# A change to a kernel

A Trainium2 kernel in Tile for eight cores. Each change is traced through the code before it is run; then its result is given, and at the end why.

## The inputs

From the reference program:

~~~python
kernel_name = 'mk_adj_resnorm_d1_adj_r2_83be5f'
_drawn_inputs = setup_float32
def setup_float32(seed: int=0):
    np.random.seed(seed)
    _w = jnp.asarray
    def _rec_inputs():
        import jax
        import jax.numpy as jnp
        _gk = jax.random.key(0)
        x = -0.0005207 + 1.001 * jax.random.normal(jax.random.fold_in(_gk, 1), (4096, 256), jnp.float32)
        _a = jax.random.bernoulli(jax.random.fold_in(_gk, 2), 0.000488281, (4096, 4096))
        _af = _a.astype(jnp.float32)
        adj = _af
        return (x, adj)
    x, adj = _rec_inputs()
    def _L0_gnn_setup():
        import jax, jax.numpy as jnp
        import numpy as np
        N = 2048
        INPUT_DIM = 256
        KEY_DIM = 64
        OUT_DIM = 256
        N_HEADS = 8
        def _xavier_normal(key, shape, gain):
            fan_in, fan_out = (shape[-2], shape[-1])
            std = gain * (2.0 / (fan_in + fan_out)) ** 0.5
            return jax.random.normal(key, shape, dtype=jnp.float32) * std
        key = jax.random.key(0)
        kx, ka, kk, kq, kv, ko = jax.random.split(key, 6)
        gain = 2.0 ** 0.5
        node_matrix = jax.random.normal(kx, (N, INPUT_DIM), dtype=jnp.float32)
        adjacency_matrix = jax.random.randint(ka, (N, N), 0, 2).astype(jnp.float32)
        Wks = _xavier_normal(kk, (N_HEADS, INPUT_DIM, KEY_DIM), gain)
        Wqs = _xavier_normal(kq, (N_HEADS, INPUT_DIM, KEY_DIM), gain)
        Wvs = _xavier_normal(kv, (N_HEADS, INPUT_DIM, KEY_DIM), gain)
        Wo = _xavier_normal(ko, (N_HEADS, KEY_DIM, OUT_DIM), gain)
        return {'node_matrix': node_matrix, 'adjacency_matrix': adjacency_matrix, 'Wks': Wks, 'Wqs': Wqs, 'Wvs': Wvs, 'Wo': Wo}
    _L0_gnn_all = _L0_gnn_setup()
    _L0_gnn_in = {k: v for k, v in _L0_gnn_all.items() if k in ('Wks', 'Wqs', 'Wvs', 'Wo')}
    del _L0_gnn_all
    return {'x': x, 'adj': adj, 'L0_gnn_Wks': _L0_gnn_in['Wks'], 'L0_gnn_Wqs': _L0_gnn_in['Wqs'], 'L0_gnn_Wvs': _L0_gnn_in['Wvs'], 'L0_gnn_Wo': _L0_gnn_in['Wo']}
def setup_float32(seed=0):
    import zlib
    import numpy as np
    out = dict(_drawn_inputs(seed))
    spreads = {}
    factors = {}
    for name, (base, spread) in spreads.items():
        noise = np.random.default_rng([zlib.crc32(name.encode()), seed]).standard_normal(out[name].shape)
        drawn = base * np.exp(spread * noise) if base else spread * noise
        out[name] = jnp.asarray(drawn.astype(out[name].dtype))
    for name, factor in factors.items():
        out[name] = (out[name] * factor).astype(out[name].dtype)
    return out
def setup_inputs():
    return {k: jnp.asarray(v).astype(jnp.bfloat16) for k, v in setup_float32(0).items()}
~~~

## The kernel

This version passes the check below.

~~~python
import numpy as np
import concourse.bass as bass
import concourse.tile as tile
from concourse import mybir
from concourse.libnrt import PhysicalAddress, get_dma_mask_from_physical, logical_to_physical_core_id
F32 = mybir.dt.float32
BF = mybir.dt.bfloat16
F16 = mybir.dt.float16
I32 = mybir.dt.int32
U32 = mybir.dt.uint32
A = mybir.AluOpType
ACTF = mybir.ActivationFunctionType
AX = mybir.AxisListType
N = 4096
D = 256
H = 8
KD = 64
HK = 512
R = 512
T = 4
E = 384
EC = 3
NB = 16
W = 256
G = 4
S = 16
RAW0 = (127 + 8) * 256
EPS = 1e-5
def input_shard_spec():
    return {"adj": (("core_a", "core_b", "hbm"), None)}
def _consts(nc):
    import ml_dtypes
    bf = ml_dtypes.bfloat16
    c = {}
    eye = np.eye(128, dtype=np.float32)
    pk = np.stack([eye * (2.0 ** b * W) for b in range(NB)], axis=1)
    c["pk"] = pk.reshape(128, NB * 128).astype(bf)
    tri = np.triu(np.ones((128, 128), np.float32), 1)
    blk = np.zeros((128, 4, H), np.float32)
    for cc in range(4):
        for p in range(128):
            blk[p, cc, (cc * 128 + p) // KD] = 1.0
    c["cb"] = np.concatenate(
        [eye, tri, tri + eye, blk.reshape(128, 32), np.broadcast_to(np.arange(1, 129), (128, 128))], axis=1
    ).astype(bf)
    h = np.zeros((128, E + S + 1), np.float32)
    h[:, :E] = np.arange(E)
    h[:, E:E + S] = np.arange(S)
    h[:, E + S] = np.arange(128) + 1
    c["ch"] = h.astype(np.float16)
    f = np.zeros((128, EC), np.float32)
    for cc in range(EC):
        f[:, cc] = cc * 128 + np.arange(128)
    c["cf"] = f
    self_raw = np.zeros((8, 128, T), np.float32)
    for r in range(8):
        for t in range(T):
            self_raw[r, :, t] = RAW0 + r * R + t * 128 + np.arange(128)
    c["sr"] = self_raw
    io = np.zeros((2, W + 128), np.float32)
    io[0, :W] = np.arange(W)
    io[0, W:] = 1.0
    c["io"] = io[:1].astype(bf)
    return {k: nc.inline_tensor(np.ascontiguousarray(v), name="kc_" + k) for k, v in c.items()}
def kernel(tc, ins, outs):
    nc = tc.nc
    x, adj = ins["x"], ins["adj"]
    wk, wq, wv, wo = (ins["L0_gnn_" + n] for n in ("Wks", "Wqs", "Wvs", "Wo"))
    out = outs[0]
    cd = _consts(nc)
    pid = nc.partition_id()
    P = 128
    from contextlib import ExitStack
    with ExitStack() as es:
        cp = es.enter_context(tc.tile_pool(name="cp", bufs=1))
        sb = es.enter_context(tc.tile_pool(name="sb", bufs=2))
        ps = es.enter_context(tc.psum_pool(name="ps", bufs=4))
        ps1 = es.enter_context(tc.psum_pool(name="ps1", bufs=1))
        ps2 = es.enter_context(tc.psum_pool(name="ps2", bufs=2))
        pkw = cp.tile([P, NB, 128], BF, name="pkw")
        io = cp.tile([1, W + 128], BF, name="io")
        cb = cp.tile([P, 128 * 3 + 32 + 128], BF, name="cb")
        ch = cp.tile([P, E + S + 1], F16, name="ch")
        cf = cp.tile([P, EC], F32, name="cf")
        selfr = cp.tile([P, T], F32, name="selfr")
        xo = cp.tile([P, T, D], BF, name="xo")
        adjs = cp.tile([P, T, N], BF, name="adjs")
        wks = cp.tile([P, H, 2, KD], BF, name="wks")
        wqs = cp.tile([P, H, 2, KD], BF, name="wqs")
        wvs = cp.tile([P, H, 2, KD], BF, name="wvs")
        wos = cp.tile([P, 4, D], BF, name="wos")
        land = cp.tile([P, 8, T, D], BF, name="land")
        yn = cp.tile([P, T, D], BF, name="yn")
        nc.scalar.dma_start(pkw[:], cd["pk"][:, :].rearrange("p (b m) -> p b m", b=NB))
        nc.scalar.dma_start(io[:], cd["io"][:, :])
        for t in range(T):
            for hf in range(2):
                nc.sync.dma_start(adjs[:, t, hf * 2048:(hf + 1) * 2048],
                                  adj[t * 128:(t + 1) * 128, hf * 2048:(hf + 1) * 2048])
        nc.scalar.dma_start(cb[:], cd["cb"][:, :])
        nc.scalar.dma_start(ch[:], cd["ch"][:, :])
        nc.scalar.dma_start(cf[:], cd["cf"][:, :])
        nc.scalar.dma_start(selfr[:], cd["sr"][bass.ds(pid, 1), :, :].rearrange("o p t -> (o p) t"))
        nc.scalar.dma_start(xo[:], x[bass.ds(pid * R, R), :].rearrange("(t p) d -> p t d", p=128))
        for wt, wd in ((wqs, wq), (wks, wk), (wvs, wv)):
            nc.scalar.dma_start(wt[:], wd[:, :, :].rearrange("h (p c) k -> p h c k", c=2))
        nc.scalar.dma_start(wos[:], wo[:, :, :].rearrange("h k o -> (h k) o").rearrange("(c p) o -> p c o", p=128))
        ident = cb[:, 0:128]
        tri_s = cb[:, 128:256]
        tri_i = cb[:, 256:384]
        blk = cb[:, 384:416].rearrange("p (c h) -> p c h", c=4)
        iota_i = cb[:, 416:544]
        iota_e = ch[:, 0:E]
        iota_s = ch[:, E:E + S]
        pidx = ch[:, E + S:E + S + 1]
        wkr = cp.tile([P, 2, HK], BF, name="wkr")
        wvr = cp.tile([P, 2, HK], BF, name="wvr")
        for src, dst in ((wks, wkr), (wvs, wvr)):
            for c in range(2):
                nc.vector.tensor_copy(dst[:, c, :].rearrange("p (h k) -> p h k", h=H), src[:, :, c, :])
        def wl(wt, c, hc):
            return wt[:, c, hc * 128:(hc + 1) * 128]
        xT = cp.tile([P, 2, R], BF, name="xT")
        for t in range(T):
            pt = ps.tile([P, 2, 128], BF, name="pt", tag="mm")
            for c in range(2):
                nc.tensor.transpose(pt[:, c, :], xo[:, t, :].rearrange("p (d c) -> p c d", c=2)[:, c, :], ident)
            nc.scalar.copy(xT[:, :, t * 128:(t + 1) * 128], pt[:])
        Q = cp.tile([P, T, HK], BF, name="Q")
        for t in range(T):
            pq = ps.tile([P, HK], F32, name="pq", tag="mm")
            for c in range(2):
                nc.tensor.matmul(pq[:], xT[:, c, t * 128:(t + 1) * 128],
                                 wqs[:, :, c, :], start=(c == 0), stop=(c == 1))
            nc.scalar.copy(Q[:, t, :], pq[:])
        vT = cp.tile([P, 4, R], BF, name="vT")
        for hc in range(4):
            pv = ps.tile([P, R], F32, name="pv", tag="mm")
            for c in range(2):
                nc.tensor.matmul(pv[:], wl(wvr, c, hc), xT[:, c, :], start=(c == 0), stop=(c == 1))
            nc.scalar.copy(vT[:, hc, :], pv[:])
        Bx = cp.tile([P, T, D], F32, name="Bx")
        for t in range(T):
            pb = ps.tile([P, D], F32, name="pb", tag="mm")
            for hc in range(4):
                nc.tensor.matmul(pb[:], vT[:, hc, t * 128:(t + 1) * 128], wos[:, hc, :],
                                 start=(hc == 0), stop=(hc == 3))
            nc.vector.tensor_tensor(Bx[:, t, :], pb[:], xo[:, t, :], A.add)
        wv_all = cp.tile([P, T, G, 8], I32, name="wv_all")
        b3_all = cp.tile([P, T, G * 8], F32, name="b3_all")
        deg_all = cp.tile([P, T], F32, name="deg_all")
        for t in range(T):
            pk = ps1.tile([P, W], F32, name="pk", tag="pk")
            nc.tensor.matmul(pk[:], io[:, W:W + 128], io[:, 0:W], start=True, stop=False)
            for b in range(NB):
                nc.tensor.matmul(pk[:], pkw[:, b, :], adjs[:, t, b * W:(b + 1) * W], start=False, stop=(b == NB - 1))
            wv = wv_all[:, t]
            for g in range(G):
                nc.vector.max(wv[:, g, :], pk[:, g * 64:(g + 1) * 64])
            wvf = wv.rearrange("p g s -> p (g s)")
            nn = sb.tile([P, 32], I32, name="nn")
            nc.vector.tensor_single_scalar(nn[:], wvf, 255, A.bitwise_and)
            bits = sb.tile([P, 32], F32, name="bits")
            nc.vector.tensor_tensor(bits[:], wvf, nn[:], A.subtract)
            hh = sb.tile([P, 3, 32], I32, name="hh")
            b1 = sb.tile([P, 32], F32, name="b1")
            b2 = sb.tile([P, 32], F32, name="b2")
            chain = [bits[:], b1[:], b2[:], b3_all[:, t, :]]
            for l in range(3):
                nc.vector.tensor_single_scalar(hh[:, l, :], chain[l].bitcast(I32), 0x7F800000, A.bitwise_and)
                nc.vector.tensor_tensor(chain[l + 1], chain[l], hh[:, l, :].bitcast(F32), A.subtract)
            ee = sb.tile([P, 3, 32], I32, name="ee")
            nc.vector.tensor_single_scalar(ee[:], hh[:], 15, A.logical_shift_right)
            jr = sb.tile([P, 3, 32], F32, name="jr")
            nc.vector.tensor_tensor(jr[:], ee[:], nn[:].unsqueeze(1).to_broadcast([P, 3, 32]), A.add)
            jj = sb.tile([P, 96], F32, name="jj")
            jrf = jr[:].rearrange("p l s -> p (l s)")
            nc.vector.scalar_tensor_tensor(jj[:], jrf, selfr[:, t:t + 1], jrf, A.not_equal, A.mult)
            js = sb.tile([P, S], F32, name="js")
            nc.vector.max(js[:, 0:8], jj[:])
            jj2 = sb.tile([P, 96], F32, name="jj2")
            nc.vector.match_replace(jj2[:], js[:, 0:8], jj[:], 0.0)
            nc.vector.max(js[:, 8:16], jj2[:])
            vd = sb.tile([P, S], F32, name="vd")
            nc.vector.tensor_scalar(vd[:], js[:], float(RAW0) - 0.5, None, A.is_gt, A.add, accum_out=deg_all[:, t:t + 1])
            degb = sb.tile([P, 1], BF, name="degb")
            nc.vector.tensor_copy(degb[:], deg_all[:, t:t + 1])
            pe = ps2.tile([P, 2], F32, name="pe", tag="sm")
            nc.tensor.matmul(pe[:, 0:1], tri_s, degb[:], start=True, stop=True)
            nc.tensor.matmul(pe[:, 1:2], tri_i, degb[:], start=True, stop=True)
            be = sb.tile([P, 2], F32, name="be")
            nc.vector.tensor_copy(be[:], pe[:])
            oa = sb.tile([P, E], BF, name="oa")
            nc.vector.tensor_scalar(oa[:], iota_e, be[:, 1:2], None, A.is_ge)
            oh = sb.tile([P, E], BF, name="oh")
            nc.vector.scalar_tensor_tensor(oh[:], iota_e, be[:, 0:1], oa[:], A.is_ge, A.subtract)
            noh = sb.tile([P, E], BF, name="noh")
            nc.vector.tensor_scalar(noh[:], oh[:], -1.0, None, A.mult)
            r16 = sb.tile([P, S + 2], F16, name="r16")
            nc.vector.tensor_scalar(r16[:, 0:S], js[:], float(RAW0 + 2048), None, A.subtract)
            nc.vector.tensor_copy(r16[:, S:S + 1], be[:, 0:1])
            nc.vector.tensor_copy(r16[:, S + 1:S + 2], pidx)
            pa = ps2.tile([P, EC, S + 2], F32, name="pa", tag="sm")
            for c in range(EC):
                nc.tensor.matmul(pa[:, c, :], oh[:, c * 128:(c + 1) * 128], r16[:], start=True, stop=True)
            rank = sb.tile([P, EC], F32, name="rank")
            nc.vector.tensor_tensor(rank[:], cf[:], pa[:, :, S], A.subtract)
            ms = sb.tile([P, EC, S], F32, name="ms")
            nc.vector.tensor_tensor(ms[:], iota_s.unsqueeze(1).to_broadcast([P, EC, S]),
                                    rank[:].unsqueeze(2).to_broadcast([P, EC, S]), A.is_equal)
            mj = sb.tile([P, EC, S], F32, name="mj")
            nc.vector.tensor_tensor(mj[:], ms[:], pa[:, :, 0:S], A.mult)
            jc = sb.tile([P, EC], F32, name="jc")
            nc.vector.tensor_reduce(jc[:], mj[:], AX.X, A.add)
            ji = sb.tile([P, EC], I32, name="ji")
            nc.vector.tensor_scalar(ji[:], jc[:], 2048.0, None, A.add)
            rowe = sb.tile([P, EC], F32, name="rowe")
            nc.vector.tensor_copy(rowe[:], pa[:, :, S + 1])
            oht = sb.tile([P, EC, 128], BF, name="oht")
            for c in range(EC):
                nc.vector.tensor_scalar(oht[:, c, :], iota_i, rowe[:, c:c + 1], None, A.is_equal)
            xe = sb.tile([P, EC, D], BF, name="xe")
            for c in range(EC):
                nc.gpsimd.indirect_dma_start(
                    out=xe[:, c, :], out_offset=None, in_=x[:, :],
                    in_offset=bass.IndirectOffsetOnAxis(ap=ji[:, c:c + 1], axis=0))
            xd = sb.tile([P, 2, E], BF, name="xd")
            for k in range(2):
                px = ps.tile([P, E], F32, name="px", tag="mm")
                nc.tensor.matmul(px[:], xo[:, t, :].rearrange("p (d c) -> p c d", c=2)[:, k, :], noh[:],
                                 start=True, stop=False)
                for c in range(EC):
                    nc.tensor.matmul(px[:, c * 128:(c + 1) * 128],
                                     xe[:, c, :].rearrange("p (d c) -> p c d", c=2)[:, k, :], ident,
                                     start=False, stop=(c == EC - 1))
                nc.scalar.copy(xd[:, k, :], px[:])
            qe = sb.tile([P, 4, E], BF, name="qe")
            pr = sb.tile([P, 4, E], BF, name="pr")
            for hc in range(4):
                pq = ps.tile([P, E], F32, name="pqe", tag="mm")
                nc.tensor.matmul(pq[:], Q[:, t, hc * 128:(hc + 1) * 128], oh[:], start=True, stop=True)
                nc.scalar.copy(qe[:, hc, :], pq[:])
                pkd = ps.tile([P, E], F32, name="pkd", tag="mm")
                for c in range(2):
                    nc.tensor.matmul(pkd[:], wl(wkr, c, hc), xd[:, c, :], start=(c == 0), stop=(c == 1))
                nc.vector.tensor_tensor(pr[:, hc, :], pkd[:], qe[:, hc, :], A.mult)
            pz = ps2.tile([P, EC, H], F32, name="pz", tag="sm")
            for c in range(EC):
                for hc in range(4):
                    nc.tensor.matmul(pz[:, c, :], pr[:, hc, c * 128:(c + 1) * 128], blk[:, hc, :],
                                     start=(hc == 0), stop=(hc == 3))
            pe8 = sb.tile([P, EC, H], BF, name="pe8")
            nc.scalar.activation(pe8[:], pz[:], ACTF.Exp, scale=0.125)
            pagg = ps1.tile([P, HK], F32, name="pagg", tag="agg")
            pden = ps2.tile([P, H], F32, name="pden", tag="sm")
            for c in range(EC):
                pv = ps.tile([P, HK], F32, name="pve", tag="mm")
                for k in range(2):
                    nc.tensor.matmul(pv[:], xd[:, k, c * 128:(c + 1) * 128], wvr[:, k, :],
                                     start=(k == 0), stop=(k == 1))
                pw = sb.tile([P, H, KD], BF, name="pw")
                nc.vector.tensor_tensor(pw[:], pv[:].rearrange("p (h k) -> p h k", h=H),
                                        pe8[:, c, :].unsqueeze(2).to_broadcast([P, H, KD]), A.mult)
                nc.tensor.matmul(pagg[:], oht[:, c, :], pw[:].rearrange("p h k -> p (h k)"),
                                 start=(c == 0), stop=(c == EC - 1))
            for c in range(EC):
                nc.tensor.matmul(pden[:], oht[:, c, :], pe8[:, c, :], start=(c == 0), stop=(c == EC - 1))
            den = sb.tile([P, H], F32, name="den")
            nc.vector.tensor_scalar(den[:], pden[:], 1.0, None, A.add)
            rden = sb.tile([P, H], F32, name="rden")
            nc.vector.reciprocal(rden[:], den[:])
            at = sb.tile([P, H, KD], BF, name="at")
            nc.vector.tensor_tensor(at[:], pagg[:].rearrange("p (h k) -> p h k", h=H),
                                    rden[:].unsqueeze(2).to_broadcast([P, H, KD]), A.mult)
            pat = ps.tile([P, 4, 128], BF, name="pat", tag="mm")
            for hc in range(4):
                nc.tensor.transpose(pat[:, hc, :], at[:].rearrange("p h k -> p (h k)")[:, hc * 128:(hc + 1) * 128], ident)
            aT = sb.tile([P, 4, 128], BF, name="aT")
            nc.scalar.copy(aT[:], pat[:])
            py = ps.tile([P, D], F32, name="py", tag="mm")
            for hc in range(4):
                nc.tensor.matmul(py[:], aT[:, hc, :], wos[:, hc, :], start=(hc == 0), stop=(hc == 3))
            yy = sb.tile([P, D], F32, name="yy")
            nc.vector.tensor_tensor(yy[:], py[:], Bx[:, t, :], A.add)
            st = sb.tile([P, 6], F32, name="st")
            nc.vector.bn_stats(st[:], yy[:])
            mv = sb.tile([P, 2], F32, name="mv")
            nc.vector.bn_aggr(mv[:], st[:])
            vb = sb.tile([P, 1], F32, name="vb")
            nc.vector.tensor_scalar(vb[:], mv[:, 1:2], EPS, None, A.add)
            lv = sb.tile([P, 1], F32, name="lv")
            nc.scalar.activation(lv[:], vb[:], ACTF.Ln)
            rs = sb.tile([P, 1], F32, name="rs")
            nc.scalar.activation(rs[:], lv[:], ACTF.Exp, scale=-0.5)
            nc.vector.tensor_scalar(yn[:, t, :], yy[:], mv[:, 0:1], rs[:, 0:1], A.subtract, A.mult)
        with tc.collective(replica_groups=[list(range(8))], sems=1, shared_outs=[land[:]]) as cc:
            for arm in tc.SwitchCoreId([mybir.EngineType.Pool], n=256):
                r = arm.logical % 8
                tgt = logical_to_physical_core_id(arm.logical - r, arm.node_id_4 & 1, trn_type="TRN2")
                pa = PhysicalAddress.from_phys(tgt)
                cc.remote_dma(land[:, r], yn[:], remote_sem=cc.sems[0], pid=pa.pnc, routing_id=pa.rid,
                              dma_engine_mask=get_dma_mask_from_physical(arm.pa.phys, tgt))
            with tc.If(pid == 0):
                cc.wait_inc(cc.sems[0], 96, acquire=[land[:]])
                for r in range(8):
                    eng = nc.sync if r % 2 == 0 else nc.scalar
                    eng.dma_start(out[r * R:(r + 1) * R, :].rearrange("(t p) d -> p t d", p=128), land[:, r])
~~~

## The check

Each version is built for the chip and then run in the instruction-level simulator with its race detector on. The run must end, and the outputs must be finite and agree with the reference within bounds. A version can fail by a data race, a semaphore race, a deadlock, NaN or inf, wrong values, a read of memory that it has not written, or a refusal by the build. The simulator fills memory that was never written with NaN and refuses most reads of bytes that still belong to an earlier tile. Tile gives a tile its slot at its first write; tiles of one tag take their slots in the order in which the code first writes them, while other ready work may be reordered; a deadlock over slots is found when the kernel is built.

## Change 1, to the kernel above

~~~diff
--- before.py
+++ after.py
@@ -24,64 +24,57 @@
 W = 256
 G = 4
 S = 16
+NSM = 24
 RAW0 = (127 + 8) * 256
 EPS = 1e-5
 def input_shard_spec():
     return {"adj": (("core_a", "core_b", "hbm"), None)}
+CB_EYE, CB_TRI, CB_BLK, CB_II, CB_IO, CB_F16, CB_F32, CB_N = 0, 128, 256, 288, 416, 672, 1072, 1080
 def _consts(nc):
     import ml_dtypes
     bf = ml_dtypes.bfloat16
-    c = {}
+    cb = np.zeros((128, CB_N), dtype=bf)
     eye = np.eye(128, dtype=np.float32)
-    pk = np.stack([eye * (2.0 ** b * W) for b in range(NB)], axis=1)
-    c["pk"] = pk.reshape(128, NB * 128).astype(bf)
-    tri = np.triu(np.ones((128, 128), np.float32), 1)
+    cb[:, CB_EYE:CB_EYE + 128] = eye.astype(bf)
+    cb[:, CB_TRI:CB_TRI + 128] = (2.0 * np.triu(np.ones((128, 128), np.float32), 1) + eye).astype(bf)
     blk = np.zeros((128, 4, H), np.float32)
-    for cc in range(4):
+    for c in range(4):
         for p in range(128):
-            blk[p, cc, (cc * 128 + p) // KD] = 1.0
-    c["cb"] = np.concatenate(
-        [eye, tri, tri + eye, blk.reshape(128, 32), np.broadcast_to(np.arange(1, 129), (128, 128))], axis=1
-    ).astype(bf)
-    h = np.zeros((128, E + S + 1), np.float32)
-    h[:, :E] = np.arange(E)
-    h[:, E:E + S] = np.arange(S)
-    h[:, E + S] = np.arange(128) + 1
-    c["ch"] = h.astype(np.float16)
-    f = np.zeros((128, EC), np.float32)
-    for cc in range(EC):
-        f[:, cc] = cc * 128 + np.arange(128)
-    c["cf"] = f
-    self_raw = np.zeros((8, 128, T), np.float32)
+            blk[p, c, (c * 128 + p) // KD] = 1.0
+    cb[:, CB_BLK:CB_BLK + 32] = blk.reshape(128, 32).astype(bf)
+    cb[:, CB_II:CB_II + 128] = np.arange(1, 129).astype(bf)
+    cb[:, CB_IO:CB_IO + W] = np.arange(W).astype(bf)
+    f16 = np.zeros((128, 400), np.float16)
+    f16[:, :E] = 2 * np.arange(E) + 1
+    f16[:, E:E + S] = 2 * np.arange(S)
+    cb[:, CB_F16:CB_F16 + 400] = f16.view(bf)
+    f32 = np.zeros((128, 4), np.float32)
+    for c in range(EC):
+        f32[:, c] = 2 * (c * 128 + np.arange(128))
+    f32[:, 3] = np.arange(128) + 1
+    cb[:, CB_F32:CB_F32 + 8] = f32.view(bf)
+    sr = np.zeros((8, 128, T), np.float32)
     for r in range(8):
         for t in range(T):
-            self_raw[r, :, t] = RAW0 + r * R + t * 128 + np.arange(128)
-    c["sr"] = self_raw
-    io = np.zeros((2, W + 128), np.float32)
-    io[0, :W] = np.arange(W)
-    io[0, W:] = 1.0
-    c["io"] = io[:1].astype(bf)
-    return {k: nc.inline_tensor(np.ascontiguousarray(v), name="kc_" + k) for k, v in c.items()}
+            sr[r, :, t] = RAW0 + r * R + t * 128 + np.arange(128)
+    return nc.inline_tensor(cb, name="kc_cb"), nc.inline_tensor(sr, name="kc_sr")
 def kernel(tc, ins, outs):
     nc = tc.nc
     x, adj = ins["x"], ins["adj"]
     wk, wq, wv, wo = (ins["L0_gnn_" + n] for n in ("Wks", "Wqs", "Wvs", "Wo"))
     out = outs[0]
-    cd = _consts(nc)
+    cd, srd = _consts(nc)
     pid = nc.partition_id()
     P = 128
+    V = nc.vector
     from contextlib import ExitStack
     with ExitStack() as es:
         cp = es.enter_context(tc.tile_pool(name="cp", bufs=1))
+        eb = es.enter_context(tc.tile_pool(name="eb", bufs=4))
         sb = es.enter_context(tc.tile_pool(name="sb", bufs=2))
-        ps = es.enter_context(tc.psum_pool(name="ps", bufs=4))
+        psm = es.enter_context(tc.psum_pool(name="psm", bufs=5))
         ps1 = es.enter_context(tc.psum_pool(name="ps1", bufs=1))
-        ps2 = es.enter_context(tc.psum_pool(name="ps2", bufs=2))
-        pkw = cp.tile([P, NB, 128], BF, name="pkw")
-        io = cp.tile([1, W + 128], BF, name="io")
-        cb = cp.tile([P, 128 * 3 + 32 + 128], BF, name="cb")
-        ch = cp.tile([P, E + S + 1], F16, name="ch")
-        cf = cp.tile([P, EC], F32, name="cf")
+        cb = cp.tile([P, CB_N], BF, name="cb")
         selfr = cp.tile([P, T], F32, name="selfr")
         xo = cp.tile([P, T, D], BF, name="xo")
         adjs = cp.tile([P, T, N], BF, name="adjs")
@@ -89,145 +82,155 @@
         wqs = cp.tile([P, H, 2, KD], BF, name="wqs")
         wvs = cp.tile([P, H, 2, KD], BF, name="wvs")
         wos = cp.tile([P, 4, D], BF, name="wos")
-        land = cp.tile([P, 8, T, D], BF, name="land")
+        land = cp.tile([P, T, 8, D], BF, name="land")
         yn = cp.tile([P, T, D], BF, name="yn")
-        nc.scalar.dma_start(pkw[:], cd["pk"][:, :].rearrange("p (b m) -> p b m", b=NB))
-        nc.scalar.dma_start(io[:], cd["io"][:, :])
-        for t in range(T):
+        epst = cp.tile([P, 1], F32, name="epst")
+        def load_adj(t):
             for hf in range(2):
                 nc.sync.dma_start(adjs[:, t, hf * 2048:(hf + 1) * 2048],
                                   adj[t * 128:(t + 1) * 128, hf * 2048:(hf + 1) * 2048])
-        nc.scalar.dma_start(cb[:], cd["cb"][:, :])
-        nc.scalar.dma_start(ch[:], cd["ch"][:, :])
-        nc.scalar.dma_start(cf[:], cd["cf"][:, :])
-        nc.scalar.dma_start(selfr[:], cd["sr"][bass.ds(pid, 1), :, :].rearrange("o p t -> (o p) t"))
+        def load_w(wt, wd):
+            nc.scalar.dma_start(wt[:], wd[:, :, :].rearrange("h (p c) k -> p h c k", c=2))
+        nc.scalar.dma_start(cb[:], cd[:, :])
+        load_adj(0)
+        load_adj(1)
         nc.scalar.dma_start(xo[:], x[bass.ds(pid * R, R), :].rearrange("(t p) d -> p t d", p=128))
-        for wt, wd in ((wqs, wq), (wks, wk), (wvs, wv)):
-            nc.scalar.dma_start(wt[:], wd[:, :, :].rearrange("h (p c) k -> p h c k", c=2))
-        nc.scalar.dma_start(wos[:], wo[:, :, :].rearrange("h k o -> (h k) o").rearrange("(c p) o -> p c o", p=128))
-        ident = cb[:, 0:128]
-        tri_s = cb[:, 128:256]
-        tri_i = cb[:, 256:384]
-        blk = cb[:, 384:416].rearrange("p (c h) -> p c h", c=4)
-        iota_i = cb[:, 416:544]
-        iota_e = ch[:, 0:E]
-        iota_s = ch[:, E:E + S]
-        pidx = ch[:, E + S:E + S + 1]
+        nc.scalar.dma_start(selfr[:], srd[bass.ds(pid, 1), :, :].rearrange("o p t -> (o p) t"))
+        load_w(wqs, wq)
+        load_w(wks, wk)
+        load_adj(2)
+        load_adj(3)
+        load_w(wvs, wv)
+        for c in range(4):
+            nc.scalar.dma_start(wos[:, c, :], wo[:, 16 * c:16 * (c + 1), :].rearrange("h k o -> k h o"))
+        ident = cb[:, CB_EYE:CB_EYE + 128]
+        tri2 = cb[:, CB_TRI:CB_TRI + 128]
+        blk = cb[:, CB_BLK:CB_BLK + 32].rearrange("p (c h) -> p c h", c=4)
+        iota_i = cb[:, CB_II:CB_II + 128]
+        iota_w = cb[0:1, CB_IO:CB_IO + W]
+        iota_e2 = cb[:, CB_F16:CB_F16 + E].bitcast(F16)
+        iota_s2 = cb[:, CB_F16 + E:CB_F16 + E + S].bitcast(F16)
+        cf2 = cb[:, CB_F32:CB_F32 + 6].bitcast(F32)
+        pidx = cb[:, CB_F32 + 6:CB_F32 + 8].bitcast(F32)
+        V.memset(epst[:], EPS)
+        ones1 = cp.tile([1, 128], BF, name="ones1")
+        V.memset(ones1[:], 1.0)
+        pkw = cp.tile([P, NB, 128], BF, name="pkw")
+        for b in range(NB):
+            V.tensor_scalar(pkw[:, b, :], ident, float(2.0 ** b * W), None, A.mult)
+        nc.scalar.preload_act_table_set("natural_log_exp_and_others")
+        st_ = [dict() for _ in range(T)]
+        words = cp.tile([P, T, G * 8], F32, name="words")
+        res3 = cp.tile([P, T, 2, G * 8], I32, name="res3")
+        deg = cp.tile([P, T], BF, name="deg")
+        scnt = cp.tile([P, T], F32, name="scnt")
+        mj_all = cp.tile([P, T, EC, S + 1], F32, name="mj_all")
+        nc.gpsimd.memset(mj_all[:], 2048.0)
+        r16_all = cp.tile([P, T, S + 2], F16, name="r16_all")
+        def ext(t):
+            s = st_[t]
+            pk = ps1.tile([P, W], F32, name="pk", tag="pk")
+            nc.tensor.matmul(pk[:], ones1[:], iota_w, start=True, stop=False)
+            for b in range(NB):
+                nc.tensor.matmul(pk[:], pkw[:, b, :], adjs[:, t, b * W:(b + 1) * W], start=False, stop=(b == NB - 1))
+            wd = words[:, t]
+            for g in range(G):
+                V.max(wd[:, g * 8:(g + 1) * 8], pk[:, g * 64:(g + 1) * 64])
+            hh = eb.tile([P, 3, 32], I32, name="hh")
+            w1 = eb.tile([P, 32], F32, name="w1")
+            w2 = eb.tile([P, 32], F32, name="w2")
+            wi = eb.tile([P, 32], I32, name="wi")
+            nn = eb.tile([P, 32], I32, name="nn")
+            V.tensor_single_scalar(hh[:, 0, :], wd.bitcast(I32), 0x7F800000, A.bitwise_and)
+            V.tensor_copy(wi[:], wd)
+            V.tensor_tensor(w1[:], wd, hh[:, 0, :].bitcast(F32), A.subtract)
+            V.tensor_single_scalar(nn[:], wi[:], 255, A.bitwise_and)
+            V.tensor_single_scalar(hh[:, 1, :], w1[:].bitcast(I32), 0x7F800000, A.bitwise_and)
+            V.tensor_tensor(w2[:], w1[:], hh[:, 1, :].bitcast(F32), A.subtract)
+            V.tensor_single_scalar(hh[:, 2, :], w2[:].bitcast(I32), 0x7F800000, A.bitwise_and)
+            jr = eb.tile([P, 3, 32], I32, name="jr")
+            V.scalar_tensor_tensor(jr[:], hh[:], 15, nn[:].unsqueeze(1).to_broadcast([P, 3, 32]),
+                                   A.logical_shift_right, A.bitwise_or)
+            js = eb.tile([P, S], F32, name="js")
+            jf = jr[:].rearrange("p l s -> p (l s)")
+            V.max(js[:, 0:8], jf)
+            jj2 = eb.tile([P, 96], F32, name="jj2")
+            V.match_replace(jj2[:], js[:, 0:8], jf, 0.0)
+            V.max(js[:, 8:16], jj2[:])
+            vd = eb.tile([P, S], F32, name="vd")
+            V.tensor_scalar(vd[:], js[:], float(RAW0) - 0.5, None, A.is_gt, A.add, accum_out=deg[:, t:t + 1])
+            r16 = r16_all[:, t]
+            V.tensor_scalar(r16[:, 0:S], js[:], float(RAW0 + 2048), None, A.subtract)
+            pe = ps1.tile([P, 64], F32, name="pe", tag="sme")
+            nc.tensor.matmul(pe[:, 60:61], tri2, deg[:, t:t + 1], start=True, stop=True)
+            ab = eb.tile([P, E], F16, name="ab")
+            V.tensor_scalar(ab[:], iota_e2, pe[:, 60:61], 0.0, A.subtract, A.abs_max)
+            V.tensor_tensor(r16[:, S:S + 1], pe[:, 60:61], deg[:, t:t + 1], A.subtract)
+            oh = eb.tile([P, E], BF, name="oh")
+            V.tensor_scalar(oh[:], ab[:], deg[:, t:t + 1], None, A.is_lt)
+            pa = pe[:, 0:EC * (S + 2)].rearrange("p (c s) -> p c s", c=EC)
+            for c in range(EC):
+                nc.tensor.matmul(pa[:, c, :], oh[:, c * 128:(c + 1) * 128], r16, start=True, stop=True)
+            rank = eb.tile([P, EC], F32, name="rank")
+            V.tensor_tensor(rank[:], cf2, pa[:, :, S], A.subtract)
+            ms = eb.tile([P, EC, S], F32, name="ms")
+            V.tensor_tensor(ms[:], iota_s2.unsqueeze(1).to_broadcast([P, EC, S]),
+                            rank[:].unsqueeze(2).to_broadcast([P, EC, S]), A.is_equal)
+            V.tensor_tensor(mj_all[:, t, :, 0:S], ms[:], pa[:, :, 0:S], A.mult)
+            ji = eb.tile([P, EC], I32, name="ji")
+            V.tensor_reduce(ji[:], mj_all[:, t], AX.X, A.add)
+            rowe = eb.tile([P, EC], F32, name="rowe")
+            V.tensor_copy(rowe[:], pa[:, :, S + 1])
+            xe = eb.tile([P, EC, D], BF, name="xe")
+            for c in range(EC):
+                nc.gpsimd.indirect_dma_start(
+                    out=xe[:, c, :], out_offset=None, in_=x[:, :],
+                    in_offset=bass.IndirectOffsetOnAxis(ap=ji[:, c:c + 1], axis=0))
+            oht = eb.tile([P, EC, 128], BF, name="oht")
+            for c in range(EC):
+                nc.gpsimd.tensor_scalar(oht[:, c, :], iota_i, rowe[:, c:c + 1], None, A.is_equal)
+            sc = eb.tile([P, S], F32, name="sc")
+            V.tensor_scalar(sc[:], js[:], selfr[:, t:t + 1], None, A.is_equal, A.add, accum_out=scnt[:, t:t + 1])
+            s.update(oh=oh, xe=xe, oht=oht)
+        for t in range(T):
+            V.tensor_copy(r16_all[:, t, S + 1:S + 2], pidx)
+        for t in range(T):
+            ext(t)
         wkr = cp.tile([P, 2, HK], BF, name="wkr")
         wvr = cp.tile([P, 2, HK], BF, name="wvr")
-        for src, dst in ((wks, wkr), (wvs, wvr)):
-            for c in range(2):
-                nc.vector.tensor_copy(dst[:, c, :].rearrange("p (h k) -> p h k", h=H), src[:, :, c, :])
-        def wl(wt, c, hc):
-            return wt[:, c, hc * 128:(hc + 1) * 128]
+        for c in range(2):
+            V.tensor_copy(wkr[:, c, :].rearrange("p (h k) -> p h k", h=H), wks[:, :, c, :])
+        for c in range(2):
+            V.tensor_copy(wvr[:, c, :].rearrange("p (k h) -> p h k", h=H), wvs[:, :, c, :])
+        nxo = cp.tile([P, T, D], BF, name="nxo")
+        V.tensor_scalar(nxo[:], xo[:], -1.0, None, A.mult)
         xT = cp.tile([P, 2, R], BF, name="xT")
         for t in range(T):
-            pt = ps.tile([P, 2, 128], BF, name="pt", tag="mm")
+            pt = psm.tile([P, 2, 128], BF, name="pt", tag="mm")
             for c in range(2):
                 nc.tensor.transpose(pt[:, c, :], xo[:, t, :].rearrange("p (d c) -> p c d", c=2)[:, c, :], ident)
             nc.scalar.copy(xT[:, :, t * 128:(t + 1) * 128], pt[:])
         Q = cp.tile([P, T, HK], BF, name="Q")
         for t in range(T):
-            pq = ps.tile([P, HK], F32, name="pq", tag="mm")
+            pq = psm.tile([P, HK], F32, name="pq", tag="mm")
             for c in range(2):
                 nc.tensor.matmul(pq[:], xT[:, c, t * 128:(t + 1) * 128],
                                  wqs[:, :, c, :], start=(c == 0), stop=(c == 1))
             nc.scalar.copy(Q[:, t, :], pq[:])
         vT = cp.tile([P, 4, R], BF, name="vT")
-        for hc in range(4):
-            pv = ps.tile([P, R], F32, name="pv", tag="mm")
-            for c in range(2):
-                nc.tensor.matmul(pv[:], wl(wvr, c, hc), xT[:, c, :], start=(c == 0), stop=(c == 1))
-            nc.scalar.copy(vT[:, hc, :], pv[:])
-        Bx = cp.tile([P, T, D], F32, name="Bx")
-        for t in range(T):
-            pb = ps.tile([P, D], F32, name="pb", tag="mm")
-            for hc in range(4):
-                nc.tensor.matmul(pb[:], vT[:, hc, t * 128:(t + 1) * 128], wos[:, hc, :],
-                                 start=(hc == 0), stop=(hc == 3))
-            nc.vector.tensor_tensor(Bx[:, t, :], pb[:], xo[:, t, :], A.add)
-        wv_all = cp.tile([P, T, G, 8], I32, name="wv_all")
-        b3_all = cp.tile([P, T, G * 8], F32, name="b3_all")
-        deg_all = cp.tile([P, T], F32, name="deg_all")
-        for t in range(T):
-            pk = ps1.tile([P, W], F32, name="pk", tag="pk")
-            nc.tensor.matmul(pk[:], io[:, W:W + 128], io[:, 0:W], start=True, stop=False)
-            for b in range(NB):
-                nc.tensor.matmul(pk[:], pkw[:, b, :], adjs[:, t, b * W:(b + 1) * W], start=False, stop=(b == NB - 1))
-            wv = wv_all[:, t]
-            for g in range(G):
-                nc.vector.max(wv[:, g, :], pk[:, g * 64:(g + 1) * 64])
-            wvf = wv.rearrange("p g s -> p (g s)")
-            nn = sb.tile([P, 32], I32, name="nn")
-            nc.vector.tensor_single_scalar(nn[:], wvf, 255, A.bitwise_and)
-            bits = sb.tile([P, 32], F32, name="bits")
-            nc.vector.tensor_tensor(bits[:], wvf, nn[:], A.subtract)
-            hh = sb.tile([P, 3, 32], I32, name="hh")
-            b1 = sb.tile([P, 32], F32, name="b1")
-            b2 = sb.tile([P, 32], F32, name="b2")
-            chain = [bits[:], b1[:], b2[:], b3_all[:, t, :]]
-            for l in range(3):
-                nc.vector.tensor_single_scalar(hh[:, l, :], chain[l].bitcast(I32), 0x7F800000, A.bitwise_and)
-                nc.vector.tensor_tensor(chain[l + 1], chain[l], hh[:, l, :].bitcast(F32), A.subtract)
-            ee = sb.tile([P, 3, 32], I32, name="ee")
-            nc.vector.tensor_single_scalar(ee[:], hh[:], 15, A.logical_shift_right)
-            jr = sb.tile([P, 3, 32], F32, name="jr")
-            nc.vector.tensor_tensor(jr[:], ee[:], nn[:].unsqueeze(1).to_broadcast([P, 3, 32]), A.add)
-            jj = sb.tile([P, 96], F32, name="jj")
-            jrf = jr[:].rearrange("p l s -> p (l s)")
-            nc.vector.scalar_tensor_tensor(jj[:], jrf, selfr[:, t:t + 1], jrf, A.not_equal, A.mult)
-            js = sb.tile([P, S], F32, name="js")
-            nc.vector.max(js[:, 0:8], jj[:])
-            jj2 = sb.tile([P, 96], F32, name="jj2")
-            nc.vector.match_replace(jj2[:], js[:, 0:8], jj[:], 0.0)
-            nc.vector.max(js[:, 8:16], jj2[:])
-            vd = sb.tile([P, S], F32, name="vd")
-            nc.vector.tensor_scalar(vd[:], js[:], float(RAW0) - 0.5, None, A.is_gt, A.add, accum_out=deg_all[:, t:t + 1])
-            degb = sb.tile([P, 1], BF, name="degb")
-            nc.vector.tensor_copy(degb[:], deg_all[:, t:t + 1])
-            pe = ps2.tile([P, 2], F32, name="pe", tag="sm")
-            nc.tensor.matmul(pe[:, 0:1], tri_s, degb[:], start=True, stop=True)
-            nc.tensor.matmul(pe[:, 1:2], tri_i, degb[:], start=True, stop=True)
-            be = sb.tile([P, 2], F32, name="be")
-            nc.vector.tensor_copy(be[:], pe[:])
-            oa = sb.tile([P, E], BF, name="oa")
-            nc.vector.tensor_scalar(oa[:], iota_e, be[:, 1:2], None, A.is_ge)
-            oh = sb.tile([P, E], BF, name="oh")
-            nc.vector.scalar_tensor_tensor(oh[:], iota_e, be[:, 0:1], oa[:], A.is_ge, A.subtract)
-            noh = sb.tile([P, E], BF, name="noh")
-            nc.vector.tensor_scalar(noh[:], oh[:], -1.0, None, A.mult)
-            r16 = sb.tile([P, S + 2], F16, name="r16")
-            nc.vector.tensor_scalar(r16[:, 0:S], js[:], float(RAW0 + 2048), None, A.subtract)
-            nc.vector.tensor_copy(r16[:, S:S + 1], be[:, 0:1])
-            nc.vector.tensor_copy(r16[:, S + 1:S + 2], pidx)
-            pa = ps2.tile([P, EC, S + 2], F32, name="pa", tag="sm")
-            for c in range(EC):
-                nc.tensor.matmul(pa[:, c, :], oh[:, c * 128:(c + 1) * 128], r16[:], start=True, stop=True)
-            rank = sb.tile([P, EC], F32, name="rank")
-            nc.vector.tensor_tensor(rank[:], cf[:], pa[:, :, S], A.subtract)
-            ms = sb.tile([P, EC, S], F32, name="ms")
-            nc.vector.tensor_tensor(ms[:], iota_s.unsqueeze(1).to_broadcast([P, EC, S]),
-                                    rank[:].unsqueeze(2).to_broadcast([P, EC, S]), A.is_equal)
-            mj = sb.tile([P, EC, S], F32, name="mj")
-            nc.vector.tensor_tensor(mj[:], ms[:], pa[:, :, 0:S], A.mult)
-            jc = sb.tile([P, EC], F32, name="jc")
-            nc.vector.tensor_reduce(jc[:], mj[:], AX.X, A.add)
-            ji = sb.tile([P, EC], I32, name="ji")
-            nc.vector.tensor_scalar(ji[:], jc[:], 2048.0, None, A.add)
-            rowe = sb.tile([P, EC], F32, name="rowe")
-            nc.vector.tensor_copy(rowe[:], pa[:, :, S + 1])
-            oht = sb.tile([P, EC, 128], BF, name="oht")
-            for c in range(EC):
-                nc.vector.tensor_scalar(oht[:, c, :], iota_i, rowe[:, c:c + 1], None, A.is_equal)
-            xe = sb.tile([P, EC, D], BF, name="xe")
-            for c in range(EC):
-                nc.gpsimd.indirect_dma_start(
-                    out=xe[:, c, :], out_offset=None, in_=x[:, :],
-                    in_offset=bass.IndirectOffsetOnAxis(ap=ji[:, c:c + 1], axis=0))
+        def own_v():
+            for hc in range(4):
+                pv = psm.tile([P, R], F32, name="pv", tag="mm")
+                for c in range(2):
+                    nc.tensor.matmul(pv[:], wvr[:, c, hc * 128:(hc + 1) * 128], xT[:, c, :], start=(c == 0), stop=(c == 1))
+                nc.scalar.copy(vT[:, hc, :], pv[:])
+        def main(t):
+            s = st_[t]
+            oh, xe, oht = s["oh"], s["xe"], s["oht"]
             xd = sb.tile([P, 2, E], BF, name="xd")
             for k in range(2):
-                px = ps.tile([P, E], F32, name="px", tag="mm")
-                nc.tensor.matmul(px[:], xo[:, t, :].rearrange("p (d c) -> p c d", c=2)[:, k, :], noh[:],
+                px = psm.tile([P, E], F32, name="px", tag="mm")
+                nc.tensor.matmul(px[:], nxo[:, t, :].rearrange("p (d c) -> p c d", c=2)[:, k, :], oh[:],
                                  start=True, stop=False)
                 for c in range(EC):
                     nc.tensor.matmul(px[:, c * 128:(c + 1) * 128],
@@ -235,73 +238,88 @@
                                      start=False, stop=(c == EC - 1))
                 nc.scalar.copy(xd[:, k, :], px[:])
             qe = sb.tile([P, 4, E], BF, name="qe")
+            ke = sb.tile([P, 4, E], BF, name="ke")
             pr = sb.tile([P, 4, E], BF, name="pr")
             for hc in range(4):
-                pq = ps.tile([P, E], F32, name="pqe", tag="mm")
+                pq = psm.tile([P, E], F32, name="pqe", tag="mm")
                 nc.tensor.matmul(pq[:], Q[:, t, hc * 128:(hc + 1) * 128], oh[:], start=True, stop=True)
                 nc.scalar.copy(qe[:, hc, :], pq[:])
-                pkd = ps.tile([P, E], F32, name="pkd", tag="mm")
+            for hc in range(4):
+                pkd = psm.tile([P, E], F32, name="pkd", tag="mm")
                 for c in range(2):
-                    nc.tensor.matmul(pkd[:], wl(wkr, c, hc), xd[:, c, :], start=(c == 0), stop=(c == 1))
-                nc.vector.tensor_tensor(pr[:, hc, :], pkd[:], qe[:, hc, :], A.mult)
-            pz = ps2.tile([P, EC, H], F32, name="pz", tag="sm")
+                    nc.tensor.matmul(pkd[:], wkr[:, c, hc * 128:(hc + 1) * 128], xd[:, c, :], start=(c == 0), stop=(c == 1))
+                nc.scalar.copy(ke[:, hc, :], pkd[:])
+                if hc % 2 == 1:
+                    V.tensor_tensor(pr[:, hc - 1:hc + 1, :], ke[:, hc - 1:hc + 1, :], qe[:, hc - 1:hc + 1, :], A.mult)
+            sm = ps1.tile([P, 64], F32, name="sm", tag="smm")
+            pz = sm[:, 0:24].rearrange("p (c h) -> p c h", c=EC)
+            pden = sm[:, 24:32]
+            prd = sm[:, 32:56].rearrange("p (c h) -> p c h", c=EC)
             for c in range(EC):
                 for hc in range(4):
                     nc.tensor.matmul(pz[:, c, :], pr[:, hc, c * 128:(c + 1) * 128], blk[:, hc, :],
                                      start=(hc == 0), stop=(hc == 3))
             pe8 = sb.tile([P, EC, H], BF, name="pe8")
-            nc.scalar.activation(pe8[:], pz[:], ACTF.Exp, scale=0.125)
-            pagg = ps1.tile([P, HK], F32, name="pagg", tag="agg")
-            pden = ps2.tile([P, H], F32, name="pden", tag="sm")
-            for c in range(EC):
-                pv = ps.tile([P, HK], F32, name="pve", tag="mm")
+            nc.scalar.activation(pe8[:], pz, ACTF.Exp, scale=0.125)
+            for c in range(EC):
+                nc.tensor.matmul(pden, oht[:, c, :], pe8[:, c, :], start=(c == 0), stop=(c == EC - 1))
+            den = sb.tile([P, H], F32, name="den")
+            V.tensor_scalar(den[:], pden, 1.0, scnt[:, t:t + 1], A.add, A.subtract)
+            rden = sb.tile([P, H], BF, name="rden")
+            with nc.allow_low_precision(reason="bf16 matmul operand"):
+                V.reciprocal(rden[:], den[:])
+            for c in range(EC):
+                nc.tensor.matmul(prd[:, c, :], oh[:, c * 128:(c + 1) * 128], rden[:], start=True, stop=True)
+            pn = sb.tile([P, EC, H], BF, name="pn")
+            V.tensor_tensor(pn[:], pe8[:], prd, A.mult)
+            ve = sb.tile([P, EC, KD, H], BF, name="ve")
+            pw = sb.tile([P, EC, KD, H], BF, name="pw")
+            for c in range(EC):
+                pv = psm.tile([P, HK], F32, name="pve", tag="mm")
                 for k in range(2):
                     nc.tensor.matmul(pv[:], xd[:, k, c * 128:(c + 1) * 128], wvr[:, k, :],
                                      start=(k == 0), stop=(k == 1))
-                pw = sb.tile([P, H, KD], BF, name="pw")
-                nc.vector.tensor_tensor(pw[:], pv[:].rearrange("p (h k) -> p h k", h=H),
-                                        pe8[:, c, :].unsqueeze(2).to_broadcast([P, H, KD]), A.mult)
-                nc.tensor.matmul(pagg[:], oht[:, c, :], pw[:].rearrange("p h k -> p (h k)"),
-                                 start=(c == 0), stop=(c == EC - 1))
-            for c in range(EC):
-                nc.tensor.matmul(pden[:], oht[:, c, :], pe8[:, c, :], start=(c == 0), stop=(c == EC - 1))
-            den = sb.tile([P, H], F32, name="den")
-            nc.vector.tensor_scalar(den[:], pden[:], 1.0, None, A.add)
-            rden = sb.tile([P, H], F32, name="rden")
-            nc.vector.reciprocal(rden[:], den[:])
-            at = sb.tile([P, H, KD], BF, name="at")
-            nc.vector.tensor_tensor(at[:], pagg[:].rearrange("p (h k) -> p h k", h=H),
-                                    rden[:].unsqueeze(2).to_broadcast([P, H, KD]), A.mult)
-            pat = ps.tile([P, 4, 128], BF, name="pat", tag="mm")
-            for hc in range(4):
-                nc.tensor.transpose(pat[:, hc, :], at[:].rearrange("p h k -> p (h k)")[:, hc * 128:(hc + 1) * 128], ident)
+                if c < 2:
+                    nc.scalar.copy(ve[:, c].rearrange("p k h -> p (k h)"), pv[:])
+                    if c == 1:
+                        V.tensor_tensor(pw[:, 0:2], ve[:, 0:2], pn[:, 0:2, :].unsqueeze(2).to_broadcast([P, 2, KD, H]), A.mult)
+                else:
+                    V.tensor_tensor(pw[:, c], pv[:].rearrange("p (k h) -> p k h", h=H),
+                                    pn[:, c, :].unsqueeze(1).to_broadcast([P, KD, H]), A.mult)
+            pag = psm.tile([P, 4, 128], F32, name="pag", tag="mm")
+            for hc in range(4):
+                for c in range(EC):
+                    nc.tensor.matmul(pag[:, hc, :], pw[:, c].rearrange("p k h -> p (k h)")[:, hc * 128:(hc + 1) * 128],
+                                     oht[:, c, :], start=(c == 0), stop=(c == EC - 1))
             aT = sb.tile([P, 4, 128], BF, name="aT")
-            nc.scalar.copy(aT[:], pat[:])
-            py = ps.tile([P, D], F32, name="py", tag="mm")
-            for hc in range(4):
-                nc.tensor.matmul(py[:], aT[:, hc, :], wos[:, hc, :], start=(hc == 0), stop=(hc == 3))
-            yy = sb.tile([P, D], F32, name="yy")
-            nc.vector.tensor_tensor(yy[:], py[:], Bx[:, t, :], A.add)
+            nc.scalar.copy(aT[:], pag[:])
+            py = psm.tile([P, D], F32, name="py", tag="mm")
+            nc.tensor.matmul(py[:], ident, xo[:, t, :], start=True, stop=False)
+            for hc in range(4):
+                nc.tensor.matmul(py[:], vT[:, hc, t * 128:(t + 1) * 128], wos[:, hc, :], start=False, stop=False)
+            for hc in range(4):
+                nc.tensor.matmul(py[:], aT[:, hc, :], wos[:, hc, :], start=False, stop=(hc == 3))
             st = sb.tile([P, 6], F32, name="st")
-            nc.vector.bn_stats(st[:], yy[:])
+            V.bn_stats(st[:], py[:])
             mv = sb.tile([P, 2], F32, name="mv")
-            nc.vector.bn_aggr(mv[:], st[:])
-            vb = sb.tile([P, 1], F32, name="vb")
-            nc.vector.tensor_scalar(vb[:], mv[:, 1:2], EPS, None, A.add)
+            V.bn_aggr(mv[:], st[:])
             lv = sb.tile([P, 1], F32, name="lv")
-            nc.scalar.activation(lv[:], vb[:], ACTF.Ln)
+            nc.scalar.activation(lv[:], mv[:, 1:2], ACTF.Ln, bias=epst[:, 0:1])
             rs = sb.tile([P, 1], F32, name="rs")
             nc.scalar.activation(rs[:], lv[:], ACTF.Exp, scale=-0.5)
-            nc.vector.tensor_scalar(yn[:, t, :], yy[:], mv[:, 0:1], rs[:, 0:1], A.subtract, A.mult)
-        with tc.collective(replica_groups=[list(range(8))], sems=1, shared_outs=[land[:]]) as cc:
-            for arm in tc.SwitchCoreId([mybir.EngineType.Pool], n=256):
-                r = arm.logical % 8
-                tgt = logical_to_physical_core_id(arm.logical - r, arm.node_id_4 & 1, trn_type="TRN2")
-                pa = PhysicalAddress.from_phys(tgt)
-                cc.remote_dma(land[:, r], yn[:], remote_sem=cc.sems[0], pid=pa.pnc, routing_id=pa.rid,
-                              dma_engine_mask=get_dma_mask_from_physical(arm.pa.phys, tgt))
+            V.tensor_scalar(yn[:, t, :], py[:], mv[:, 0:1], rs[:, 0:1], A.subtract, A.mult)
+        with tc.collective(replica_groups=[list(range(8))], sems=T, shared_outs=[land[:]]) as cc:
+            for t in range(T):
+                if t == 0:
+                    own_v()
+                main(t)
+                for arm in tc.SwitchCoreId([mybir.EngineType.Pool], n=256):
+                    r = arm.logical % 8
+                    tgt = logical_to_physical_core_id(arm.logical - r, arm.node_id_4 & 1, trn_type="TRN2")
+                    pa = PhysicalAddress.from_phys(tgt)
+                    cc.remote_dma(land[:, t, r], yn[:, t], remote_sem=cc.sems[t], pid=pa.pnc, routing_id=pa.rid,
+                                  dma_engine_mask=get_dma_mask_from_physical(arm.pa.phys, tgt))
             with tc.If(pid == 0):
-                cc.wait_inc(cc.sems[0], 96, acquire=[land[:]])
-                for r in range(8):
-                    eng = nc.sync if r % 2 == 0 else nc.scalar
-                    eng.dma_start(out[r * R:(r + 1) * R, :].rearrange("(t p) d -> p t d", p=128), land[:, r])
+                for t in range(T):
+                    cc.wait_inc(cc.sems[t], 96, acquire=[land[:, t]])
+                    nc.sync.dma_start(out[:, :].rearrange("(r t p) d -> t p r d", r=8, p=128)[t], land[:, t])
~~~

### Trace

1. Hunks, in diff order.
- Constants: `cb` becomes one packed bf16 table of 1080 columns, with f16 and f32 bits stored as bf16. `pk`, `io`, `ch`, `cf` go.
- Pools: `eb` with 4 buffers; `psm` with 5 banks under tag `mm`; `ps1` with tags `pk`, `sme`, `smm`.
- Loads: reordered; `wos` comes from four permuted DMAs; `land` becomes [P,T,8,D].
- On-chip constants: `epst`, `ones1`, `pkw`, and an activation table preload.
- `ext(t)`: f32 `words`, the self edge kept and counted in `scnt`, `oh` from a distance test, `mj_all` with an extra column.
- `wvr` goes to (k h) order; `nxo`; `own_v`.
- `main(t)`: shared bank `sm`, `rden` spread to edges by `prd`, transposed aggregate `pag`, residual in `py`.
- Collective: four semaphores, a send per tile, `main` inside, four output DMAs.

2. Packed table. Offsets are eye 0–127, tri 128–255, blk 256–287, ii 288–415, io 416–671, f16 672–1071, f32 1072–1079. Byte 2144 and byte 2156 (`pidx`) are multiples of 4, and the row of 2160 bytes divides by 4. `cf2` takes 6 columns, so 3 floats; `pidx` takes the last one. Could the bits be bf16 NaNs? The largest f16 is 767 and the f32 values are small integers, so no all-ones bf16 exponent occurs. Everything read is filled.

3. PSUM space: 5 + 1 + 1 + 1 = 8 banks. `pag` is 4*128*4 = 2048 bytes, exactly one. SBUF is far from the limit: `adjs` 32 KiB, `land` 16 KiB, four `eb` sets of about 6 KiB, two `sb` sets of about 18 KiB.

4. Packing. `pkw[:, b, :]` is ident times 2^b*256, at most 2^23, exact in bf16. `pk` is w plus the bit sum, below 2^24, exact in fp32. `words` copies the maxima exactly.

5. Does the exponent chain survive leaving w inside the word? Take w=5 with bits b=0 and b=3: the word is 2309. First exponent 127+11, so jr = 138*256|5, which is RAW0+3*256+5. Then w1=261 gives 135*256|5, which is RAW0+5. Then w2=5 gives 129*256|5, below RAW0=34560. A leftover w of at most 255 gives at most 134*256+255 = 34559, under the threshold 34559.5. Invalid entries are thus not counted, and valid ones sort above them.

6. `jr` combines a logical shift and an or, int32 in and out, both bit-vector operations, which the Trainium skill's page on DVE scalar operands calls exact on the 32-bit lane. `V.max` and `match_replace` then take int32 values below 2^16, exact in fp32. Mixed dtypes in `match_replace` are not covered by the Trainium skill; nothing printed rules them out.

7. Edge ownership. `tri2` gives pe = 2*start + deg. With start 10 and deg 3, pe=23. Edge 10: |21-23|=2<3, in. Edge 12: |25-23|=2, in. Edge 9: |19-23|=4, out. Edge 13: 4, out. These integers are exact in f16. Column S of `r16` is pe-deg = 2*start, so rank = 2e-2*start, matched with `iota_s2` = 0,2,..,30. Correct.

8. Index. Valid `r16` is j-2048, within -2048..2047, exact in f16. `mj_all` column 16 holds 2048 from the memset, and the reduce gives j. For an unowned edge, pa is zero and rank is 2e; can it match 2s≤30? Only if fewer than 16 edges existed in a tile, where about 256 are expected; even then pa is 0, so ji=2048, in bounds. An invalid `r16` is no lower than -36608, finite in f16, and is multiplied by zero.

9. Does keeping the self edge alter the softmax? Its xd is x_i-x_i=0, so it adds exp(0)=1 to `pden` and zero to values. `den` = pden+1-scnt removes it. `scnt` compares js with RAW0+row, the same code as step 5. The edge total grows by hardly anything against 384.

10. Bank `sme`: pe at column 60, pa at 0–53. The `pa` matmuls start with start=True and clear bits over the bank, not data. Both readers of column 60 (`ab`, `r16`) feed `pa`, so they are earlier. Each `pa` block is a single matmul, so no accumulation is lost.

11. Bank `smm`: each `pz` group closes its four matmuls before the next starts. `pden` needs `pe8`, which reads pz first. `prd` needs `rden`, which needs den, which has read pden. No open group is cleared, and the data chain orders the engines on the bank.

12. `prd` is oh-chunk transposed times rden: the owner's reciprocal per edge. For unowned edges it is 0, so pn=0; their pz is 0 since qe is 0, and nothing becomes infinite. `pn` and `mj` each have one PSUM input, which VectorE allows.

13. `wvr` columns are k*8+h. The `pv` view "(k h)" agrees, and `pn` broadcasts over k. Chunk hc of `pag` has partition (k-16hc)*8+h. `wos[:, c, :]` is filled from k in 16c..16c+15, then h: partition k_local*8+h. `vT` uses the same chunks. The contraction agrees.

14. Is that load legal? Its destination is [128,256] and its source view [16,8,256]. Element counts agree (32768) and the walk order is k, h, o. Only the DRAM side has extra dims; the SBUF side steps partitions through dim 0, as the Trainium skill's DMA page requires. Whether the builder demands equal shapes is not shown; this remains a risk.

15. `pag` hc groups run to completion in turn; later starts clear bits only. `py` opens with ident times xo and stays in its own bank until hc=3; the vT terms come from `own_v`, called before `main(0)`. `bn_stats` reads 256 fp32 from PSUM.

16. Low precision. `rden` is under `allow_low_precision`. `deg` is a bf16 `accum_out` outside it, and `ji` is an int32 reduce outside it. Counts up to 16 are exact, so the numbers are right. Whether the builder objects to the bf16 accumulator is not printed. A [P,1] bf16 scalar is legal by the Trainium skill's VectorE page.

17. Slots. `oh`, `xe`, `oht` live from `ext` to `main`: four of each in four buffers, no reuse. `mm` tiles are drained shortly after they are written, and `py` is first written after `pag`. `pk` and `sme` are freed by VectorE reads that do not depend on a later `ext`. No cycle appears. `res3` is never written and never read.

18. Instruction neighbours. Pool runs indirect loads and `oht` in `ext`, on SBUF only. Three free dims in the `pw` operand [P,2,KD,H] match the 3-D tensor_tensor layout.

19. Collective. Send t reads `yn[:, t]` after its write and lands in `land[:, t, r]`, disjoint over (t,r). `sems[t]` gets one send per core with the same engine masks and 128 partitions, so the total 96 of the single send carries over per tile. Separate semaphores keep tile t+1 from filling tile t's count. Each `wait_inc` acquires `land[:, t]` before the store that reads it. The output view [t] is [p,r,d], matching [128,8,256].

20. Weighing. No certain fault was found. Remaining risks are refusals: the `wos` shape mismatch and the bf16 `accum_out`. The riskiest new access is the read of `land[:, t]`, closed by `cc.wait_inc(cc.sems[t], 96, acquire=[land[:, t]])`. The forecast is a pass, with refusal by the build as the main alternative.

Verdict before the run: it passes the check (chance of passing: 70 in 100).

### Result

The version was refused by the build.

~~~text
ValueError: Not accumulating in float32! This might be a precision bug. Fix or silence `with nc.allow_low_precision(reason=...):`
~~~

## Trying a fix

Step 16 found it: the message "Not accumulating in float32!" fits the I32 `tensor_reduce` into `ji` that it names, outside `allow_low_precision`. The line is not named. The patch gives it, and the bf16 `deg` too, an F32 accumulator and a separate conversion.

~~~diff
--- before.py
+++ after.py
@@ -123,5 +123,5 @@
         words = cp.tile([P, T, G * 8], F32, name="words")
         res3 = cp.tile([P, T, 2, G * 8], I32, name="res3")
-        deg = cp.tile([P, T], BF, name="deg")
+        deg = cp.tile([P, T], F32, name="deg")
         scnt = cp.tile([P, T], F32, name="scnt")
         mj_all = cp.tile([P, T, EC, S + 1], F32, name="mj_all")
@@ -163,5 +163,7 @@
             V.tensor_scalar(r16[:, 0:S], js[:], float(RAW0 + 2048), None, A.subtract)
             pe = ps1.tile([P, 64], F32, name="pe", tag="sme")
-            nc.tensor.matmul(pe[:, 60:61], tri2, deg[:, t:t + 1], start=True, stop=True)
+            degb = eb.tile([P, 1], BF, name="degb")
+            V.tensor_copy(degb[:], deg[:, t:t + 1])
+            nc.tensor.matmul(pe[:, 60:61], tri2, degb[:], start=True, stop=True)
             ab = eb.tile([P, E], F16, name="ab")
             V.tensor_scalar(ab[:], iota_e2, pe[:, 60:61], 0.0, A.subtract, A.abs_max)
@@ -179,5 +181,7 @@
             V.tensor_tensor(mj_all[:, t, :, 0:S], ms[:], pa[:, :, 0:S], A.mult)
             ji = eb.tile([P, EC], I32, name="ji")
-            V.tensor_reduce(ji[:], mj_all[:, t], AX.X, A.add)
+            jc = eb.tile([P, EC], F32, name="jc")
+            V.tensor_reduce(jc[:], mj_all[:, t], AX.X, A.add)
+            V.tensor_copy(ji[:], jc[:])
             rowe = eb.tile([P, EC], F32, name="rowe")
             V.tensor_copy(rowe[:], pa[:, :, S + 1])
~~~

Both accumulators become F32; counts up to 16 convert exactly to BF, and indices 0 to 4095 exactly to I32. The matmul keeps BF operands, and `degb` and `jc` add two small tiles to `eb` without touching PSUM. The permuted `wos` loads and `match_replace` stand before both accumulations, so they had been accepted by the calls that build them. A later refusal or a race in the parts never reached, mainly the collective, remains the main risk. Chance of passing: 77 in 100.

The patched version stopped with an error in the simulator.

~~~text
concourse.bass_interp.WorkerFailure: Worker process crashed during simulation: 1 (exit code 1), 2 (exit code 1), 3 (exit code 1), 4 (exit code 1), 5 (exit code 1), 6 (exit code 1), 7 (exit code 1), 8 (exit code 1)
Worker 1 raised NotImplementedError: DVE TensorScalarPtr wait:S[PE_88]>=43 out=[dt.float16@ab_225_set:[[384, 128], [1, 384]]] in=[dt.float16@cb_116_set+672:[[1080, 128], [1, 384]], dt.float32@pe_221_set+60:[[64, 128], [1, 1]], 0] op0=AluOpType.subtract reverse0=False op1=AluOpType.abs_max reverse1=False apply_transpose=False is_tensor_scalar_addr=False is_scalar_tensor_tensor=False is_tensor_tensor_scan=False negate_second_output=False  update:S[DVE_88]++1 layer=timed_kernel: abs_max has no VectorE implementation on trn2 (neuron-cc rejects it); use GpSimd
(The other workers' errors are in this exception's `raised`, and on stderr.)
~~~

### A second try, on top of the first

The first fault is gone: the build accepts the F32 accumulators, and the simulator now shows another fault that the refusal hid. Worker 1 stops at a DVE TensorScalarPtr whose output is `ab` and whose inputs are `cb` from column 672 (`iota_e2`) and column 60 of `pe`, with `op1=AluOpType.abs_max`; the message says VectorE has no such operation on trn2. That is the added line `V.tensor_scalar(ab[:], iota_e2, pe[:, 60:61], 0.0, A.subtract, A.abs_max)`, the only use of `abs_max`. The test must stay |d| < deg with d = 2e+1-pe. Both sides are nonnegative, so d*d < deg*deg is equivalent, also for deg 0. Squares need F32, as 767*767 = 588289 exceeds F16. Staying on VectorE lets `pe` be read in PSUM, which GpSimd cannot reach.

~~~diff
--- before.py
+++ after.py
@@ -166,9 +166,13 @@
             V.tensor_copy(degb[:], deg[:, t:t + 1])
             nc.tensor.matmul(pe[:, 60:61], tri2, degb[:], start=True, stop=True)
-            ab = eb.tile([P, E], F16, name="ab")
-            V.tensor_scalar(ab[:], iota_e2, pe[:, 60:61], 0.0, A.subtract, A.abs_max)
+            ab = eb.tile([P, E], F32, name="ab")
+            V.tensor_scalar(ab[:], iota_e2, pe[:, 60:61], None, A.subtract)
+            sq = eb.tile([P, E], F32, name="sq")
+            V.tensor_tensor(sq[:], ab[:], ab[:], A.mult)
+            dq = eb.tile([P, 1], F32, name="dq")
+            V.tensor_tensor(dq[:], deg[:, t:t + 1], deg[:, t:t + 1], A.mult)
             V.tensor_tensor(r16[:, S:S + 1], pe[:, 60:61], deg[:, t:t + 1], A.subtract)
             oh = eb.tile([P, E], BF, name="oh")
-            V.tensor_scalar(oh[:], ab[:], deg[:, t:t + 1], None, A.is_lt)
+            V.tensor_scalar(oh[:], sq[:], dq[:], None, A.is_lt)
             pa = pe[:, 0:EC * (S + 2)].rearrange("p (c s) -> p c s", c=EC)
             for c in range(EC):
~~~

Subtract, mult and is_lt replace the missing operation. The distances stay under about a thousand, so squares stay below 2^24 and are exact in F32. The F32 `ab` and new `sq` and `dq` add about 2.3 KiB per partition to each of the four `eb` sets, well within SBUF. PSUM is unchanged. The code after this line in `ext`, and all of `main` and the collective, remain unproved in simulation, with wrong values or an unsupported form as the risk. Chance of passing: 80 in 100.

The patched version passed the check.

The check passes, so the VectorE distance test by squares is accepted, and the patched version was not run on a chip. The patch cures both faults for the check and adds no order. It gives up the bf16 `deg`, the direct I32 reduction and the one-instruction F16 distance. That each needs an F32 accumulator is unproven: `deg` and `jc` were changed together, so no run shows that `deg` had to change.

## Why change 1 failed

Two rules decide. The builder checks the dtype of an add `tensor_reduce`'s result outside `allow_low_precision`, a rule that comes from its message; exact small values do not satisfy it. The kernel before the change was protected by F32 `jc`, converted by a separate instruction. The one scope in the failing version, `with nc.allow_low_precision(reason="bf16 matmul operand")`, encloses just `V.reciprocal(rden[:], den[:])`.

The second rule comes from the simulator: an ALU operation must exist on the engine that issues it, and building the instruction does not establish that. Before the change, edge ownership came from `A.is_ge` against the two bounds and a subtraction, so no absolute value was needed.

On a chip. The build refuses this version, so no program exists and nothing reaches a chip.

The trace in hindsight. Step 16 went wrong. It found the place, `ji`, then let exact numbers stand in for permission and called only the builder's view of the bf16 accumulator "not printed". The code gave a hint the other way: a mere bf16 `V.reciprocal` had been wrapped in `allow_low_precision`, and the check's failure list names a refusal by the build. The old kernel's F32 `jc` was the contrast to draw.

Step 7 worked out the distance test and its arithmetic holds, but it did not ask whether VectorE can execute `A.abs_max`, an operation that the change brings in. Step 20 listed the bf16 `accum_out` as a risk, dropped `ji`, and still forecast a pass. Its other named risk, the `wos` load of step 14, is not a fault: the patched version keeps those lines and passes.

To carry over. When a change retypes an `accum_out` or a `tensor_reduce` destination from F32 to bf16 or I32, check the dtype rule at that instruction, since exact values do not satisfy a check made on dtype. When it brings in an ALU operation that the kernel did not use before, check as well that the issuing engine has it.
